# A change to a kernel

A Trainium2 kernel in Tile for eight cores. Each change is traced through the code before it is run; then its result is given, and at the end why.

## The inputs

From the reference program:

~~~python
kernel_name = 'mk_xattn_seq_d1_seqx_r2_5455ae'
~~~

The reference program's inputs, by name, type and shape, before any split over the cores:

~~~text
x: bfloat16 [32, 512, 512]
ctx_1024: bfloat16 [32, 77, 512]
L0_xattn_Wq: bfloat16 [512, 1024]
L0_xattn_bq: bfloat16 [1024]
L0_xattn_Wk: bfloat16 [512, 1024]
L0_xattn_bk: bfloat16 [1024]
L0_xattn_Wv: bfloat16 [512, 1024]
L0_xattn_bv: bfloat16 [1024]
L0_xattn_Wo: bfloat16 [1024, 512]
L0_xattn_bo: bfloat16 [512]
L0_xattn_ln_gamma: bfloat16 [512]
L0_xattn_ln_beta: bfloat16 [512]
~~~

## The kernel

This version passes the check below.

~~~python
from concourse import bass, mybir
from concourse.libnrt import (
    CoreAddress,
    get_dma_mask_from_physical,
    logical_to_physical_core_id,
)
from concourse.kernels.custom_comms.mesh import tile_mesh_allgather_device
from concourse.masks import make_identity
F32 = mybir.dt.float32
BF16 = mybir.dt.bfloat16
AF = mybir.ActivationFunctionType
ALU = mybir.AluOpType
AX = mybir.AxisListType
ET = mybir.EngineType
NC = 8
NB = 4
S = 512
D = 512
T = 77
H = 16
DH = 64
HD = H * DH
KT = D // 128
EPS = 1e-5
N_ARMS = 512
P_LIMIT = 2.0**56
R_LIMIT = 2.0**39
TINY = 2.0**-62
P_ = "L0_xattn_"
def input_shard_spec():
    ax = ("core_a", "core_b", "hbm")
    return {"x": (ax, None, None), "ctx_1024": (ax, None, None)}
def kernel(tc, ins, outs):
    nc = tc.nc
    out = outs[0]
    x, ctx = ins["x"], ins["ctx_1024"]
    Wq, Wk, Wv, Wo = (ins[P_ + n] for n in ("Wq", "Wk", "Wv", "Wo"))
    bq, bk, bv, bo = (ins[P_ + n] for n in ("bq", "bk", "bv", "bo"))
    gam, bet = ins[P_ + "ln_gamma"], ins[P_ + "ln_beta"]
    from contextlib import ExitStack
    with ExitStack() as es:
        cst = es.enter_context(tc.tile_pool(name="cst", bufs=1))
        landp = es.enter_context(tc.tile_pool(name="land", bufs=1))
        drp = es.enter_context(tc.tile_pool(name="landd", bufs=1, space=bass.MemoryType.DRAM))
        nc.scalar.preload_act_table_set("natural_log_exp_and_others")
        CN = NB * T
        x_sb = [cst.tile([128, 4, D], BF16, name=f"x{b}") for b in range(NB)]
        ctx_sb = cst.tile([128, 3, D], BF16, name="ctx_sb")
        wq_sb = [cst.tile([128, KT, 512], BF16, name=f"wq{i}") for i in range(2)]
        wk_sb = [cst.tile([128, KT, 512], BF16, name=f"wk{i}") for i in range(2)]
        wv_sb = [cst.tile([128, KT, 512], BF16, name=f"wv{i}") for i in range(2)]
        wo_sb = cst.tile([128, 8, D], BF16, name="wo")
        vrow = cst.tile([24, 128], BF16, name="vrow")
        bvb = cst.tile([128, HD], BF16, name="bvb")
        bob = cst.tile([128, D], BF16, name="bob")
        cflat = ctx[:, :, :].rearrange("b t d -> (b t) d")
        def xload(b):
            nc.sync.dma_start(out=x_sb[b][:], in_=x[b].rearrange("(p j) d -> p j d", j=4))
        def wload(dst, src, i):
            nc.sync.dma_start(
                out=dst[i][:], in_=src[:, i * 512 : (i + 1) * 512].rearrange("(k p) n -> p k n", p=128)
            )
        for i in (0, 2, 1):
            r1 = min(CN, (i + 1) * 128)
            nc.sync.dma_start(out=ctx_sb[: r1 - i * 128, i, :], in_=cflat[i * 128 : r1, :])
        for h in range(2):
            nc.sync.dma_start(
                out=x_sb[0][:, 2 * h : 2 * h + 2, :],
                in_=x[0].rearrange("(p j) d -> p j d", j=4)[:, 2 * h : 2 * h + 2, :],
            )
        nc.scalar.dma_start(out=vrow[16:20, :], in_=gam[:].rearrange("(k p) -> k p", p=128))
        nc.scalar.dma_start(out=vrow[20:24, :], in_=bet[:].rearrange("(k p) -> k p", p=128))
        nc.scalar.dma_start(out=vrow[8:16, :], in_=bk[:].rearrange("(k p) -> k p", p=128))
        nc.scalar.dma_start(out=vrow[0:8, :], in_=bq[:].rearrange("(k p) -> k p", p=128))
        wload(wk_sb, Wk, 0)
        wload(wv_sb, Wv, 0)
        wload(wq_sb, Wq, 0)
        nc.sync.dma_start(out=bvb[:], in_=bv[:].partition_broadcast(128))
        wload(wk_sb, Wk, 1)
        xload(1)
        wload(wq_sb, Wq, 1)
        wload(wv_sb, Wv, 1)
        nc.sync.dma_start(out=bob[:], in_=bo[:].partition_broadcast(128))
        wo_v = Wo[:, :].rearrange("(g j f i) n -> f j i g n", g=4, j=4, f=2, i=32)
        wo_d = wo_sb[:].rearrange("p (g f) n -> f p g n", f=2)
        for j in range(4):
            for f in range(2):
                nc.sync.dma_start(out=wo_d[f, 32 * j : 32 * j + 32], in_=wo_v[f, j])
        xload(2)
        xload(3)
        wrm = cst.tile([128, 512], BF16, name="wrm")
        nc.vector.memset(wrm[:], 0.5)
        ident = cst.tile([128, 128], BF16, name="ident")
        make_identity(nc, ident[:])
        ones = cst.tile([128, 32], BF16, name="ones")
        nc.gpsimd.memset(ones[:], 1.0)
        vecf = cst.tile([128, 24], F32, name="vecf")
        epst = cst.tile([128, 1], F32, name="epst")
        nc.gpsimd.memset(epst[:], EPS)
        accP = cst.tile([128, NB * 8], F32, name="accP")
        accR = cst.tile([128, NB * 4 + 1], F32, name="accR")
        nc.gpsimd.memset(accP[:], 0.0)
        tiny = cst.tile([128, 1], F32, name="tiny")
        nc.gpsimd.memset(tiny[:], TINY)
        NF = NB * 12 + 1
        ok = cst.tile([128, NF], BF16, name="ok")
        ok_all = cst.tile([128, NC, NF], BF16, name="ok_all")
        cnt = cst.tile([1, 2], F32, name="cnt")
        flag = cst.tile([1, 1], mybir.dt.int32, name="flag")
        mvc = cst.tile([128, 3, 2], F32, name="mvc")
        nc.gpsimd.memset(mvc[:], 1.0)
        kT = [cst.tile([128, CN], BF16, name=f"kT{m}") for m in range(8)]
        xcT = cst.tile([128, KT, CN], BF16, name="xcT")
        vflat = [cst.tile([min(128, CN - i * 128), HD], BF16, name=f"vf{i}") for i in range(3)]
        v_sb = [vflat[0]] + [cst.tile([T, HD], BF16, name=f"v{b}") for b in range(1, NB)]
        chunks = [(b, 2 * h, 2, 0, D) for b in range(2) for h in range(2)]
        chunks += [(2, j, 1, 0, D) for j in range(4)] + [(3, 0, 1, 0, D)]
        chunks += [(3, j, 1, c, D // 2) for j in (1, 2, 3) for c in (0, D // 2)]
        K_LOC = 8
        land = []
        for k, (b, j0, nj, c0, ncol) in enumerate(chunks):
            if b < 2:
                land.append(drp.tile([7, 128, nj * ncol], BF16, name=f"land{k}"))
            else:
                land.append(landp.tile([128, 7, nj * ncol], BF16, name=f"land{k}"))
        def slot(k, i):
            return land[k][i, :, :] if chunks[k][0] < 2 else land[k][:, i, :]
        wkp = es.enter_context(tc.tile_pool(name="work", bufs=2))
        pmm = es.enter_context(tc.tile_pool(name="pmm", bufs=2, space=bass.MemoryType.PSUM))
        pss = es.enter_context(tc.tile_pool(name="pss", bufs=2, space=bass.MemoryType.PSUM))
        pav = es.enter_context(tc.tile_pool(name="pav", bufs=1, space=bass.MemoryType.PSUM))
        es2 = es.enter_context(ExitStack())
        cc = es2.enter_context(
            tc.collective(
                replica_groups=[list(range(NC))],
                shared_outs=[t[:] for t in land] + [ok_all[:]],
                sems=len(chunks) + 2,
            )
        )
        res = {}
        def send(k, src):
            b, j0, nj, c0, ncol = chunks[k]
            js, cs = slice(j0, j0 + nj), slice(c0, c0 + ncol)
            for arm in tc.SwitchCoreId([ET.Pool, ET.SP], n=N_ARMS):
                rank = arm.logical % NC
                base = arm.logical - rank
                node = arm.node_id_4
                r0 = logical_to_physical_core_id(base, node)
                if rank == 0:
                    if k == 0:
                        cc.wait_entry_barrier(synchronizes=[])
                    inc = 0
                    for r in range(1, NC):
                        inc += get_dma_mask_from_physical(logical_to_physical_core_id(base + r, node), r0).bit_count()
                    nc.sync.dma_start(out=out[b].rearrange("(p j) d -> p j d", j=4)[:, js, cs], in_=src)
                    cc.wait_inc(cc.sems[k], inc, acquire=[land[k][:]])
                    dst = out[:, :, :].rearrange("(c b) (p j) d -> b p c j d", c=NC, j=4)
                    if b < 2:
                        for c in range(1, NC):
                            nc.sync.dma_start(
                                out=dst[b, :, c, js, cs], in_=slot(k, c - 1).rearrange("p (j d) -> p j d", d=ncol)
                            )
                    else:
                        nc.sync.dma_start(
                            out=dst[b, :, 1:, js, cs].rearrange("p c j d -> p c (j d)"), in_=land[k][:]
                        )
                else:
                    to = CoreAddress.from_physical(r0)
                    mask = get_dma_mask_from_physical(arm.pa.phys, r0)
                    cc.remote_dma(
                        slot(k, rank - 1),
                        src.rearrange("p j d -> p (j d)"),
                        remote_sem=cc.sems[k],
                        pid=to.pnc,
                        routing_id=to.rid,
                        dma_engine_mask=mask,
                        local_sem=cc.sems[len(chunks) + 1] if k >= K_LOC else None,
                    )
                    if k == len(chunks) - 1:
                        cc.wait_inc(
                            cc.sems[len(chunks) + 1],
                            (len(chunks) - K_LOC) * mask.bit_count(),
                            acquire_for_writing=[res[i][:] for i in range(K_LOC, len(chunks))],
                            block_collective=True,
                        )
        es2.enter_context(tc.manual_schedule(engines={ET.PE, ET.Activation, ET.DVE}))
        NU = 4 * NB
        lnst = {}
        def ln_stats(key, i, ap, n, nt=4):
            if key not in lnst:
                st = wkp.tile([128, nt, 6], F32, name=f"st_{key}", tag="st")
                mv = mvc if key == "c" else wkp.tile([128, nt, 2], F32, name=f"mv_{key}", tag="mv")
                rs = wkp.tile([128, nt], F32, name=f"rs_{key}", tag="rs")
                lnst[key] = (st, mv, rs, [])
            st, mv, rs, _ = lnst[key]
            nc.vector.bn_stats(st[:n, i, :], ap)
            nc.vector.bn_aggr(mv[:n, i, :], st[:n, i, :])
        def ln_rstd(key):
            st, mv, rs, _ = lnst[key]
            nc.scalar.activation(rs[:], mv[:, :, 1], AF.Ln, bias=epst[:])
            nc.scalar.activation(rs[:], rs[:], AF.Exp, scale=-0.5)
        def ln_norm(key, i, ap, n):
            st, mv, rs, xns = lnst[key]
            xn = wkp.tile([128, D], BF16, name=f"xn_{key}{i}", tag="xn", bufs=8)
            nc.vector.tensor_scalar(xn[:n, :], ap, mv[:n, i, 0:1], rs[:n, i : i + 1], ALU.subtract, ALU.mult)
            xns.append((xn, n))
        def act_stats(key, i, ap, n):
            mv = lnst[key][1]
            nm = wkp.tile([128, 1], F32, name=f"nm_{key}{i}", tag="nm")
            junk = wkp.tile([128, D], BF16, name=f"ju_{key}{i}", tag="ju", bufs=1)
            nc.scalar.activation(junk[:n], ap, AF.Identity, scale=-(D**-1.5), accum_out=nm[:n])
            nc.scalar.activation(junk[:n], ap, AF.Square, bias=nm[:n], scale=D**-0.5, accum_out=mv[:n, i, 1:2])
            nc.gpsimd.tensor_scalar(mv[:n, i, 0:1], nm[:n], -(D**0.5), None, ALU.mult)
        def x_stats(b, j):
            ln_stats(f"x{b}", j, x_sb[b][:, j, :], 128)
        def x_norm(b, j):
            ln_norm(f"x{b}", j, x_sb[b][:, j, :], 128)
            nc.gpsimd.tensor_tensor(x_sb[b][:, j, :], x_sb[b][:, j, :], bob[:], ALU.add)
        def transp(xns, dst, ks, name, pool, tag, eng):
            pt = pool.tile([128, len(ks), 512], BF16, name=f"pt_{name}{ks[0]}", tag=tag)
            for i, k in enumerate(ks):
                off = 0
                for xn, n in xns:
                    nc.tensor.transpose(pt[:, i, off : off + n], xn[:n, k * 128 : (k + 1) * 128], ident[:n, :n])
                    off += n
            for i, k in enumerate(ks):
                g_, b_ = vecf[:, 16 + k : 17 + k], vecf[:, 20 + k : 21 + k]
                if eng == "act":
                    nc.scalar.activation(dst[:, k, :off], pt[:, i, :off], AF.Identity, bias=b_, scale=g_)
                else:
                    nc.vector.tensor_scalar(dst[:, k, :off], pt[:, i, :off], g_, b_, ALU.mult, ALU.add)
        xsT, qT, pT, oT = {}, {}, {}, {}
        def xT(b, ks, eng):
            if ks[0] == 0:
                xsT[b] = wkp.tile([128, KT, S], BF16, name=f"xsT{b}", tag="xsT")
            transp(lnst[f"x{b}"][3], xsT[b], ks, f"x{b}", pav, f"o{ks[0] // 2}", eng)
        def bank(name, where):
            pool = {"mm": pmm, "s": pss}.get(where, pav)
            return pool.tile([128, 512], F32, name=name, tag=where)
        def kproj(m, eng="dve", where="mm"):
            ps = bank(f"kps{m}", where)
            w = wk_sb[m // 4]
            for k in range(KT):
                nc.tensor.matmul(
                    ps[:, :CN],
                    w[:, k, (m % 4) * 128 : (m % 4 + 1) * 128],
                    xcT[:, k, :],
                    start=k == 0,
                    stop=k == KT - 1,
                )
            bias = vecf[:, 8 + m : 9 + m]
            if eng == "act":
                nc.scalar.activation(kT[m][:], ps[:, :CN], AF.Identity, bias=bias)
            else:
                nc.vector.tensor_scalar(kT[m][:], ps[:, :CN], bias, None, ALU.add)
        def vproj(i, n, where="mm"):
            r0, r1 = i * 128, min(CN, (i + 1) * 128)
            cs = slice(n * 512, (n + 1) * 512)
            ps = bank(f"vps{i}{n}", where)
            for k in range(KT):
                nc.tensor.matmul(
                    ps[: r1 - r0, :], xcT[:, k, r0:r1], wv_sb[n][:, k, :], start=k == 0, stop=k == KT - 1
                )
            nc.vector.tensor_tensor(vflat[i][:, cs], ps[: r1 - r0, :], bvb[: r1 - r0, cs], ALU.add)
            for b in range(1, NB):
                lo, hi = max(r0, b * T), min(r1, (b + 1) * T)
                if lo < hi:
                    nc.sync.dma_start(out=v_sb[b][lo - b * T : hi - b * T, cs], in_=vflat[i][lo - r0 : hi - r0, cs])
        def unit(u):
            b, g = divmod(u, 4)
            if b < NB - 1:
                return b, 0, S, [[2 * g], [2 * g + 1]]
            return b, 128 * g, 128, [[0, 1, 2, 3], [4, 5, 6, 7]]
        def qproj(u, q2, where="mm"):
            b, t0, nt, prs = unit(u)
            ps = bank(f"qps{u}{q2}", where)
            qT[u, q2] = wkp.tile([128, S], BF16, name=f"qT{u}{q2}", tag="qT", bufs=4)
            for i, p in enumerate(prs[q2]):
                w = wq_sb[p // 4]
                c = slice(i * nt, (i + 1) * nt)
                for k in range(KT):
                    nc.tensor.matmul(
                        ps[:, c],
                        w[:, k, (p % 4) * 128 : (p % 4 + 1) * 128],
                        xsT[b][:, k, t0 : t0 + nt],
                        start=k == 0,
                        stop=k == KT - 1,
                    )
            n, p0 = len(prs[q2]), prs[q2][0]
            if n == 1:
                bias = vecf[:, p0 : p0 + 1]
                if q2 and u % 4:
                    nc.scalar.activation(qT[u, q2][:], ps[:], AF.Identity, bias=bias)
                else:
                    nc.vector.tensor_scalar(qT[u, q2][:], ps[:], bias, None, ALU.add)
            else:
                nc.vector.tensor_tensor(
                    qT[u, q2][:].rearrange("p (i t) -> p i t", i=n),
                    ps[:].rearrange("p (i t) -> p i t", i=n),
                    vecf[:, p0 : p0 + n].unsqueeze(2).to_broadcast([128, n, nt]),
                    ALU.add,
                )
        def scores(u):
            b, t0, nt, prs = unit(u)
            pT[u] = wkp.tile([T, 4, S], BF16, name=f"pT{u}", tag="pT", bufs=3)
            for q2 in range(2):
                sp = pss.tile([T, 2, S], F32, name=f"s{u}{q2}", tag="s")
                for i, p in enumerate(prs[q2]):
                    c = slice(i * nt, (i + 1) * nt)
                    for a in range(2):
                        nc.tensor.matmul(
                            sp[:, a, c],
                            kT[p][64 * a : 64 * a + 64, b * T : (b + 1) * T],
                            qT[u, q2][64 * a : 64 * a + 64, c],
                            start=True,
                            stop=True,
                        )
                n = 2 * u + q2
                nc.scalar.activation(
                    pT[u][:, 2 * q2 : 2 * q2 + 2, :], sp[:], AF.Exp, scale=0.125, accum_out=accP[:T, n : n + 1]
                )
        def head_cols(u):
            b, t0, nt, prs = unit(u)
            heads = []
            for q2 in range(2):
                for i, p in enumerate(prs[q2]):
                    for a in range(2):
                        heads.append((2 * p + a, pT[u][:, 2 * q2 + a, i * nt : (i + 1) * nt]))
            g0 = min(h for h, _ in heads) // 4
            return [(h, h % 4, slice((h // 4 - g0) * nt, (h // 4 - g0 + 1) * nt), src) for h, src in heads]
        def av(u):
            b, t0, nt, prs = unit(u)
            hc = head_cols(u)
            pd = pmm.tile([128, S], F32, name=f"pd{u}", tag="mm")
            for h, j, c, src in hc:
                nc.tensor.matmul(pd[32 * j : 32 * j + 32, c], ones[:T, :], src, start=True, stop=True)
            lr = wkp.tile([128, S], F32, name=f"lr{u}", tag="lr")
            cols = [slice(0, S)] if u < NU - 1 else [slice(0, S // 2), slice(S // 2, S)]
            for i, c in enumerate(cols):
                nc.scalar.activation(lr[:, c], pd[:, c], AF.Ln, bias=tiny[:])
                nc.scalar.activation(lr[:, c], lr[:, c], AF.Exp, scale=-1.0, accum_out=accR[:, u + i : u + i + 1])
            pos = []
            for f in range(2):
                po = pav.tile([128, S], F32, name=f"po{u}{f}", tag=f"o{f}")
                pos.append(po)
                for h, j, c, src in hc:
                    c0 = h * DH + 32 * f
                    nc.tensor.matmul(
                        po[32 * j : 32 * j + 32, c], v_sb[b][:T, c0 : c0 + 32], src, start=True, stop=True
                    )
                oT[u, f] = wkp.tile([128, S], BF16, name=f"oT{u}{f}", tag="oT", bufs=20)
            for c in cols:
                for f in range(2):
                    nc.vector.tensor_tensor(oT[u, f][:, c], pos[f][:, c], lr[:, c], ALU.mult)
        def oproj(k, i):
            b, j0, nj, n0, ncol = chunks[k]
            j = j0 + i
            if i == 0:
                if k < K_LOC:
                    res[k] = wkp.tile([128, nj, ncol], BF16, name=f"res{k}", tag="res", bufs=4)
                else:
                    res[k] = cst.tile([128, nj, ncol], BF16, name=f"res{k}")
            ps = pmm.tile([128, 512], F32, name=f"ops{k}{i}", tag="mm")
            act = k == len(chunks) - 3
            for m in range(8):
                g, f = divmod(m, 2)
                if b < NB - 1:
                    src = oT[4 * b + g, f][:, j * 128 : (j + 1) * 128]
                else:
                    src = oT[4 * b + j, f][:, g * 128 : (g + 1) * 128]
                w = wo_sb[:, 2 * g + f, n0 : n0 + ncol]
                nc.tensor.matmul(ps[:, :ncol], src, w, start=m == 0, stop=m == 7 and not act)
            xr = x_sb[b][:, j, n0 : n0 + ncol]
            if act:
                nc.tensor.matmul(ps[:, :ncol], ident[:], xr, start=False, stop=True)
                nc.scalar.activation(res[k][:, i, :], ps[:, :ncol], AF.Identity)
            else:
                nc.vector.tensor_tensor(res[k][:, i, :], ps[:, :ncol], xr, ALU.add)
            if i == nj - 1:
                send(k, res[k][:])
        def flags_send():
            nc.vector.tensor_scalar(ok[:, : NB * 8], accP[:], P_LIMIT, None, ALU.is_le)
            nc.vector.tensor_scalar(ok[:, NB * 8 :], accR[:], R_LIMIT, None, ALU.is_le)
            inc = cc.remote_dma_broadcast_einops(
                ok_all[:], ok[:], remote_sem=cc.sems[len(chunks)], repeat="R p f -> S p R f"
            )
            cc.wait_inc(cc.sems[len(chunks)], inc, acquire=[ok_all[:]])
        def flags_reduce():
            pf = pmm.tile([1, 512], F32, name="pf", tag="mm")
            nc.tensor.matmul(
                pf[:, : NC * NF], ones[:, :1], ok_all[:].rearrange("p r f -> p (r f)"), start=True, stop=True
            )
            nc.vector.tensor_reduce(cnt[:, 0:1], pf[:, : NC * NF], AX.X, ALU.add)
            nc.vector.tensor_scalar(flag[:], cnt[:, 0:1], 128.0 * NC * NF - 0.5, None, ALU.is_lt)
        ctiles = [(ctx_sb[: min(128, CN - i * 128), i, :], min(128, CN - i * 128)) for i in range(3)]
        ln_stats("c", 0, *ctiles[0], 3)
        act_stats("c", 2, *ctiles[2])
        ln_stats("c", 1, *ctiles[1], 3)
        ln_rstd("c")
        x_stats(0, 0)
        act_stats("x0", 3, x_sb[0][:, 3, :], 128)
        wz = pmm.tile([128, 512], F32, name="warm", tag="mm")
        for i in range(14):
            nc.tensor.matmul(wz[:], wrm[:, :128], wrm[:], start=True, stop=True)
        pv = pmm.tile([128, 24], BF16, name="pv", tag="mm")
        nc.tensor.transpose(pv[:], vrow[:], ident[:24, :24])
        for i, (ap, n) in enumerate(ctiles):
            ln_norm("c", i, ap, n)
        nc.vector.tensor_copy(vecf[:], pv[:])
        for k in range(KT):
            pool, tag = (pav, f"o{k}") if k < 2 else (pss, "s")
            transp(lnst["c"][3], xcT, [k], "c", pool, tag, ["dve", "act"][k % 2])
        x_stats(0, 1)
        x_stats(0, 2)
        kproj(0, "dve")
        ln_rstd("x0")
        for j in range(4):
            x_norm(0, j)
        kproj(1, "act")
        kproj(2, "act", "s")
        kproj(3, "act", "s")
        xT(0, [0, 1], "dve")
        xT(0, [2, 3], "act")
        vproj(0, 0)
        qproj(0, 0)
        qproj(0, 1)
        kproj(4)
        oq = [(k, i) for k in range(len(chunks)) for i in range(chunks[k][2])]
        n_o = [0] * 4 + [1] * 8 + [3, 2, 0, 3, 3]
        hooks = {}
        for nb in range(1, NB):
            u0 = 4 * (nb - 1)
            stat_at = [(u0 - 1, "E") if u0 else (0, "A"), (u0, "B"), (u0, "C"), (u0, "E")]
            norm_at = [(u0 + 1, "B"), (u0 + 1, "C"), (u0 + 1, "E"), (u0 + 1, "E")]
            for j in range(4):
                hooks.setdefault(stat_at[j], []).append((x_stats, (nb, j)))
                hooks.setdefault(norm_at[j], []).append((x_norm, (nb, j)))
            hooks.setdefault((u0 + 1, "A"), []).append((ln_rstd, (f"x{nb}",)))
        v_at = {1: (0, 1), 3: (1, 1), 4: (2, 0), 7: (2, 1)}
        def hook(u, p):
            for f, args in hooks.pop((u, p), []):
                f(*args)
        for u in range(NU + 1):
            b, g = divmod(u, 4)
            nxt = b + 1 if b + 1 < NB else None
            if u:
                av(u - 1)
            if u < NU:
                scores(u)
            hook(u, "A")
            if nxt and g == 3:
                for _ in range(n_o[u]):
                    oproj(*oq.pop(0))
            if u + 1 < NU:
                qproj(u + 1, 0)
                hook(u, "B")
                q1 = "o0"
                if u == 0:
                    kproj(5, "act", "o0")
                    q1 = "mm"
                if u in v_at:
                    vproj(*v_at[u], "o0")
                    q1 = "o1"
                if nxt and g == 2:
                    xT(nxt, [0, 1], "dve")
                    q1 = "mm"
                qproj(u + 1, 1, q1)
                hook(u, "C")
                if nxt and g == 2:
                    xT(nxt, [2, 3], "act")
            if u == 0:
                kproj(6, "dve", "o1")
            if u == 1:
                kproj(7)
            if u == 2:
                vproj(1, 0)
            if not (nxt and g == 3):
                for i in range(n_o[u]):
                    if u == NU and i == n_o[u] - 1:
                        flags_send()
                    oproj(*oq.pop(0))
            hook(u, "E")
        assert not hooks and not oq
        flags_reduce()
        es2.close()
        bad = nc.values_load(flag[0:1, 0:1], min_val=0, max_val=1)
        with tc.If(bad != 0):
            mine = drp.tile([NB, S, D], BF16, name="fb_mine")
            every = drp.tile([NC, NB, S, D], BF16, name="fb_all")
            for b in range(NB):
                key = f"f{b}"
                xr = [wkp.tile([128, 2, D], BF16, name=f"fx{b}{h}", tag="res", bufs=4) for h in range(2)]
                xv = x[b].rearrange("(p j) d -> p j d", j=4)
                for h in range(2):
                    nc.sync.dma_start(out=xr[h][:], in_=xv[:, 2 * h : 2 * h + 2, :])
                for j in range(4):
                    ln_stats(key, j, xr[j // 2][:, j % 2, :], 128)
                ln_rstd(key)
                for j in range(4):
                    ln_norm(key, j, xr[j // 2][:, j % 2, :], 128)
                xs = wkp.tile([128, KT, S], BF16, name=f"fxsT{b}", tag="xsT")
                for ks in ([0, 1], [2, 3]):
                    transp(lnst[key][3], xs, ks, key, pav, f"o{ks[0] // 2}", "dve")
                fo = {}
                for g in range(4):
                    pt = wkp.tile([T, 4, S], BF16, name=f"fp{b}{g}", tag="pT", bufs=3)
                    for q2 in range(2):
                        p = 2 * g + q2
                        ps = pmm.tile([128, S], F32, name=f"fq{b}{p}", tag="mm")
                        for k in range(KT):
                            nc.tensor.matmul(
                                ps[:],
                                wq_sb[p // 4][:, k, (p % 4) * 128 : (p % 4 + 1) * 128],
                                xs[:, k, :],
                                start=k == 0,
                                stop=k == KT - 1,
                            )
                        q = wkp.tile([128, S], BF16, name=f"fqT{b}{p}", tag="qT", bufs=4)
                        nc.vector.tensor_scalar(q[:], ps[:], vecf[:, p : p + 1], None, ALU.add)
                        for a in range(2):
                            for j in range(4):
                                nm = f"{b}{p}{a}{j}"
                                c = slice(j * 128, (j + 1) * 128)
                                sp = pmm.tile([128, 512], F32, name=f"fs{nm}", tag="mm")
                                nc.tensor.matmul(
                                    sp[:, :T],
                                    q[64 * a : 64 * a + 64, c],
                                    kT[p][64 * a : 64 * a + 64, b * T : (b + 1) * T],
                                    start=True,
                                    stop=True,
                                )
                                sm = wkp.tile([128, 4], F32, name=f"fm{nm}", tag="fm")
                                nc.vector.tensor_reduce(sm[:, 0:1], sp[:, :T], AX.X, ALU.max)
                                nc.vector.tensor_scalar(sm[:, 1:2], sm[:, 0:1], -0.125, None, ALU.mult)
                                e = wkp.tile([128, T], BF16, name=f"fe{nm}", tag="fe")
                                nc.scalar.activation(
                                    e[:], sp[:, :T], AF.Exp, bias=sm[:, 1:2], scale=0.125, accum_out=sm[:, 2:3]
                                )
                                nc.vector.reciprocal(sm[:, 3:4], sm[:, 2:3])
                                en = wkp.tile([128, T], BF16, name=f"fn{nm}", tag="fn")
                                nc.vector.tensor_scalar(en[:], e[:], sm[:, 3:4], None, ALU.mult)
                                tp = pss.tile([T, 128], BF16, name=f"ft{nm}", tag="s")
                                nc.tensor.transpose(tp[:], en[:], ident[:])
                                nc.vector.tensor_copy(pt[:, 2 * q2 + a, c], tp[:])
                    for f in range(2):
                        po = pav.tile([128, S], F32, name=f"fpo{b}{g}{f}", tag=f"o{f}")
                        for j in range(4):
                            c0 = (4 * g + j) * DH + 32 * f
                            nc.tensor.matmul(
                                po[32 * j : 32 * j + 32, :], v_sb[b][:T, c0 : c0 + 32], pt[:, j, :], start=True, stop=True
                            )
                        fo[g, f] = wkp.tile([128, S], BF16, name=f"fo{b}{g}{f}", tag="oT", bufs=20)
                        nc.vector.tensor_copy(fo[g, f][:], po[:])
                for h in range(2):
                    r = wkp.tile([128, 2, D], BF16, name=f"fr{b}{h}", tag="res", bufs=4)
                    for i in range(2):
                        j = 2 * h + i
                        ps = pmm.tile([128, 512], F32, name=f"fops{b}{j}", tag="mm")
                        for m in range(8):
                            nc.tensor.matmul(
                                ps[:],
                                fo[m // 2, m % 2][:, j * 128 : (j + 1) * 128],
                                wo_sb[:, m, :],
                                start=m == 0,
                                stop=m == 7,
                            )
                        nc.vector.tensor_tensor(r[:, i, :], ps[:], x_sb[b][:, j, :], ALU.add)
                    nc.sync.dma_start(
                        out=mine[b].rearrange("(p j) d -> p j d", j=4)[:, 2 * h : 2 * h + 2, :], in_=r[:]
                    )
            tile_mesh_allgather_device(tc, every[:], mine[:], replica_groups=[list(range(NC))])
            for c in range(NC):
                nc.sync.dma_start(out=out[c * NB : (c + 1) * NB], in_=every[c])
~~~

## The check

Each version is built for the chip and then run in the instruction-level simulator with its race detector on. The run must end, and the outputs must be finite and agree with the reference within bounds. A version can fail by a data race, a semaphore race, a deadlock, NaN or inf, wrong values, a read of memory that it has not written, or a refusal by the build. The simulator fills memory that was never written with NaN and refuses most reads of bytes that still belong to an earlier tile. Tile gives a tile its slot at its first write; tiles of one tag take their slots in the order in which the code first writes them, while other ready work may be reordered; a deadlock over slots is found when the kernel is built. The race detector takes semaphore waits and drains, with what follows from them, as order. Queue order serves between TensorE's matmuls and transposes, except in the row-tile case below; on another engine it does not order a compute instruction's write after an earlier compute instruction's read, whatever the distance. It also counts as data races, when nothing orders them, two engines on one PSUM bank and 32-partition quadrant, reads included; two matmuls from different row tiles of one tiling mode into one bank and quadrant; and two Pool instructions in which different Q7 cores both read or both write the same 16 partitions, the cores being counted from each operand's start partition. A wait on an engine's compute instruction covers its earlier compute instructions. Most reads of SBUF or PSUM bytes last written under another tensor's name are refused, padding included.

## Change 1, to the kernel above

~~~diff
--- before.py
+++ after.py
@@ -68,11 +68,11 @@
                 out=x_sb[0][:, 2 * h : 2 * h + 2, :],
                 in_=x[0].rearrange("(p j) d -> p j d", j=4)[:, 2 * h : 2 * h + 2, :],
             )
-        nc.scalar.dma_start(out=vrow[16:20, :], in_=gam[:].rearrange("(k p) -> k p", p=128))
-        nc.scalar.dma_start(out=vrow[20:24, :], in_=bet[:].rearrange("(k p) -> k p", p=128))
-        nc.scalar.dma_start(out=vrow[8:16, :], in_=bk[:].rearrange("(k p) -> k p", p=128))
-        nc.scalar.dma_start(out=vrow[0:8, :], in_=bq[:].rearrange("(k p) -> k p", p=128))
+        nc.sync.dma_start(out=vrow[16:20, :], in_=gam[:].rearrange("(k p) -> k p", p=128))
+        nc.sync.dma_start(out=vrow[20:24, :], in_=bet[:].rearrange("(k p) -> k p", p=128))
         wload(wk_sb, Wk, 0)
+        nc.sync.dma_start(out=vrow[8:16, :], in_=bk[:].rearrange("(k p) -> k p", p=128))
+        nc.sync.dma_start(out=vrow[0:8, :], in_=bq[:].rearrange("(k p) -> k p", p=128))
         wload(wv_sb, Wv, 0)
         wload(wq_sb, Wq, 0)
         nc.sync.dma_start(out=bvb[:], in_=bv[:].partition_broadcast(128))
@@ -186,24 +186,25 @@
         es2.enter_context(tc.manual_schedule(engines={ET.PE, ET.Activation, ET.DVE}))
         NU = 4 * NB
         lnst = {}
-        def ln_stats(key, i, ap, n, nt=4):
+        def ln_stats(key, i, ap, n, nt=4, aggr=True):
             if key not in lnst:
                 st = wkp.tile([128, nt, 6], F32, name=f"st_{key}", tag="st")
                 mv = mvc if key == "c" else wkp.tile([128, nt, 2], F32, name=f"mv_{key}", tag="mv")
                 rs = wkp.tile([128, nt], F32, name=f"rs_{key}", tag="rs")
-                lnst[key] = (st, mv, rs, [])
+                lnst[key] = (st, mv, rs, {})
             st, mv, rs, _ = lnst[key]
             nc.vector.bn_stats(st[:n, i, :], ap)
-            nc.vector.bn_aggr(mv[:n, i, :], st[:n, i, :])
+            if aggr:
+                nc.vector.bn_aggr(mv[:n, i, :], st[:n, i, :])
         def ln_rstd(key):
             st, mv, rs, _ = lnst[key]
             nc.scalar.activation(rs[:], mv[:, :, 1], AF.Ln, bias=epst[:])
             nc.scalar.activation(rs[:], rs[:], AF.Exp, scale=-0.5)
-        def ln_norm(key, i, ap, n):
+        def ln_norm(key, i, ap, n, eng=None):
             st, mv, rs, xns = lnst[key]
             xn = wkp.tile([128, D], BF16, name=f"xn_{key}{i}", tag="xn", bufs=8)
-            nc.vector.tensor_scalar(xn[:n, :], ap, mv[:n, i, 0:1], rs[:n, i : i + 1], ALU.subtract, ALU.mult)
-            xns.append((xn, n))
+            (eng or nc.vector).tensor_scalar(xn[:n, :], ap, mv[:n, i, 0:1], rs[:n, i : i + 1], ALU.subtract, ALU.mult)
+            xns[i] = (xn, n)
         def act_stats(key, i, ap, n):
             mv = lnst[key][1]
             nm = wkp.tile([128, 1], F32, name=f"nm_{key}{i}", tag="nm")
@@ -213,14 +214,14 @@
             nc.gpsimd.tensor_scalar(mv[:n, i, 0:1], nm[:n], -(D**0.5), None, ALU.mult)
         def x_stats(b, j):
             ln_stats(f"x{b}", j, x_sb[b][:, j, :], 128)
-        def x_norm(b, j):
-            ln_norm(f"x{b}", j, x_sb[b][:, j, :], 128)
+        def x_norm(b, j, eng=None):
+            ln_norm(f"x{b}", j, x_sb[b][:, j, :], 128, eng)
             nc.gpsimd.tensor_tensor(x_sb[b][:, j, :], x_sb[b][:, j, :], bob[:], ALU.add)
         def transp(xns, dst, ks, name, pool, tag, eng):
             pt = pool.tile([128, len(ks), 512], BF16, name=f"pt_{name}{ks[0]}", tag=tag)
             for i, k in enumerate(ks):
                 off = 0
-                for xn, n in xns:
+                for _, (xn, n) in sorted(xns.items()):
                     nc.tensor.transpose(pt[:, i, off : off + n], xn[:n, k * 128 : (k + 1) * 128], ident[:n, :n])
                     off += n
             for i, k in enumerate(ks):
@@ -393,9 +394,11 @@
             nc.vector.tensor_reduce(cnt[:, 0:1], pf[:, : NC * NF], AX.X, ALU.add)
             nc.vector.tensor_scalar(flag[:], cnt[:, 0:1], 128.0 * NC * NF - 0.5, None, ALU.is_lt)
         ctiles = [(ctx_sb[: min(128, CN - i * 128), i, :], min(128, CN - i * 128)) for i in range(3)]
-        ln_stats("c", 0, *ctiles[0], 3)
+        for i in range(2):
+            ln_stats("c", i, *ctiles[i], 3, aggr=False)
         act_stats("c", 2, *ctiles[2])
-        ln_stats("c", 1, *ctiles[1], 3)
+        for i in range(2):
+            nc.vector.bn_aggr(mvc[:, i, :], lnst["c"][0][:, i, :])
         ln_rstd("c")
         x_stats(0, 0)
         act_stats("x0", 3, x_sb[0][:, 3, :], 128)
@@ -412,9 +415,10 @@
             transp(lnst["c"][3], xcT, [k], "c", pool, tag, ["dve", "act"][k % 2])
         x_stats(0, 1)
         x_stats(0, 2)
-        kproj(0, "dve")
+        kproj(0, "act")
         ln_rstd("x0")
-        for j in range(4):
+        x_norm(0, 3, nc.gpsimd)
+        for j in range(3):
             x_norm(0, j)
         kproj(1, "act")
         kproj(2, "act", "s")
@@ -454,13 +458,13 @@
             if u + 1 < NU:
                 qproj(u + 1, 0)
                 hook(u, "B")
-                q1 = "o0"
+                q1 = "mm" if g == 3 or u == NU - 2 else "o0"
                 if u == 0:
                     kproj(5, "act", "o0")
                     q1 = "mm"
                 if u in v_at:
                     vproj(*v_at[u], "o0")
-                    q1 = "o1"
+                    q1 = "mm" if g == 3 else "o1"
                 if nxt and g == 2:
                     xT(nxt, [0, 1], "dve")
                     q1 = "mm"
~~~

### Trace

1. The diff in its order:
   - Four `vrow` loads move from `nc.scalar` to `nc.sync`, the bk and bq ones behind `wload(wk_sb, Wk, 0)`.
   - `ln_stats` gains `aggr`, and `lnst[key][3]` becomes a dict.
   - `ln_norm` and `x_norm` gain `eng`, and `xns[i] = (xn, n)` replaces the append.
   - `transp` walks `sorted(xns.items())`.
   - The context statistics run two `bn_stats`, then `act_stats`, then two `bn_aggr` on full rows of `mvc`.
   - `kproj(0)` is evacuated by ScalarE.
   - `x_norm(0, 3, nc.gpsimd)` comes first, then j = 0, 1, 2 on VectorE.
   - `q1` becomes "mm" for g == 3 and for u == NU-2, in both branches. This touches tags mm, o0 and o1.

2. Loads. Is every row of `vrow` written before `nc.tensor.transpose(pv[:], vrow[:], ident[:24, :24])`? The rows are 16:20, 20:24, 8:16 and 0:8, together all 24, each in [k, 128] form. The transpose stands far below all four, so it depends on each. The queue of issue matters only for time, because a dependent waits on completion. No cast arises that was not there before, since the tile and sources are unchanged. This closes.

3. Context statistics. CN = 4*77 = 308, so the tiles hold 128, 128 and 52 rows. `ln_stats("c", 0, ..., aggr=False)` creates the entry, so `act_stats("c", 2, ...)` finds `lnst["c"][1]`, which is `mvc`. Does `nc.vector.bn_aggr(mvc[:, i, :], lnst["c"][0][:, i, :])` read unwritten rows of `st`? For i = 0 and 1, n is 128, so `st[:128, i, :]` was filled by `bn_stats`. Index 2 of `st` is never read. Rows 52:128 of `mvc[:, 2, :]` hold the memset 1.0. `ln_rstd("c")` then reads three variances per partition, all written: two by VectorE, one by ScalarE's `accum_out`. The mean of index 2 comes from the Pool multiply, which the later `ln_norm` depends on. Closed by the row count 128.

4. Dict order. For x0 the insertion order is 3, 0, 1, 2. Would the transposed columns be permuted? `for _, (xn, n) in sorted(xns.items())` compares distinct integer keys first, so it yields 0, 1, 2, 3 and offsets 0, 128, 256, 384. For "c" the offsets are 0, 128, 256 and end at 308. The fallback's `transp(lnst[key][3], xs, ks, ...)` goes through the same loop with keys 0 to 3. No other reader of the list remains.

5. The `xn` slots. The tag has 8 buffers. First writes in code order: c0, c1, c2, x03, x00, x01, x02, which is seven slots. x1's first tile takes the eighth; x1's second reuses c0's, whose readers are the context transposes, long past. Can the Pool write of `xn_x03` preceding VectorE's `xn_x00` make a cycle? The Pool write needs `rs` from `ln_rstd("x0")` and `mv`, both produced by earlier code on ScalarE, VectorE and Pool. None of these waits on x00, x01 or x02. No cycle.

6. The new Pool instruction. `(eng or nc.vector).tensor_scalar(xn[:n, :], ap, mv[:n, i, 0:1], rs[:n, i : i + 1], ALU.subtract, ALU.mult)` has bf16 SBUF input and output and two fp32 [128, 1] scalars. No operand is in PSUM, which the Trainium skill forbids to GpSimd. All start at partition 0, so core k serves partitions 16k to 16k+15 in every operand; no two cores meet on the same 16 partitions. Whether Pool takes pointer scalars in this op the Trainium skill does not say. The kernel already uses `nc.gpsimd.tensor_scalar` with an immediate.

7. Its neighbour on Pool. The next Pool instruction for j = 3 is `nc.gpsimd.tensor_tensor(x_sb[b][:, j, :], x_sb[b][:, j, :], bob[:], ALU.add)`, which overwrites what the norm reads. In the old version the reader was on VectorE. Does anything order this write after the read, now that both are on Pool and queue order does not count? The dependency is an ordinary write-after-read on one tile, x_sb[0], recorded from the access history, and Tile emits the semaphores for such dependencies, same engine or not; `bn_stats` followed by `bn_aggr` on `st` rests on that already. No critical section surrounds it. ScalarE's earlier reads in `act_stats("x0", 3, ...)` precede `ln_rstd("x0")`, whose result the Pool norm awaits. The Pool multiply that writes `mv[:, 3, 0:1]` is likewise a tracked read-after-write. The remaining doubt is whether the adjacent same-engine wait is emitted; the generated waits are not printed.

8. `kproj(0, "act")`. ScalarE reads `ps[:, :308]` with `bias = vecf[:, 8:9]`, as kproj(1) does with `vecf[:, 9:10]`. `vecf` is copied by VectorE before. The order on ScalarE becomes the kproj(0) evacuation, `ln_rstd("x0")`, then kproj(1). kproj(0) needs xcT, whose writers are the four earlier `transp` calls. `ln_rstd("x0")` needs VectorE's x_stats(0, 1) and (0, 2), which do not wait on kproj. No ring forms.

9. PSUM tags. mm has two banks, s has two slots of two banks, o0 and o1 one each: 2 + 4 + 2 = 8 banks, unchanged. Can a second "mm" projection hold a slot that its own release needs?
   - u = 3: av(2) takes pd, read by Ln within av. n_o[3] = 0. qproj(4, 0) takes mm, evacuated by VectorE at once; vproj(1, 1) takes o0; qproj(4, 1) takes the slot pd left.
   - u = 7: oproj takes mm and evacuates, qproj(8, 0) and qproj(8, 1) follow, vproj(2, 1) in o0 between.
   - u = 11: the same without vproj.
   - u = 14: pd15's predecessor pd13, then qproj(15, 0) and qproj(15, 1), then oproj.
   Every reader of an mm tile stands before the next-but-one allocation on its in-order engine. u = 15 makes no qproj.

10. Contents of those banks. For units up to 11 a qproj writes all 512 columns with start on k == 0. For units 12 to 15 four groups of 128 columns run one after another in one bank, each stopped before the next starts. The evacuation reads 512 written columns. K is 128 in each, so no row tiles differ. For q1 in u = 1 and u = 4 the branch still gives "o1", and u = 2, 6, 10 still end at "mm".

11. Weighing. No shape, index or slot count breaks. The riskiest new access is the Pool overwrite of `x_sb[0][:, 3, :]` directly behind the Pool norm that reads it; Tile's tracked write-after-read on that tile closes it. A lesser doubt is the legality of two pointer scalars on Pool. The forecast is a pass, with a data race on that overwrite as the first alternative.

Verdict before the run: it passes the check (chance of passing: 82 in 100).

### Result

The version passed the check.

## Why change 1 passed

A near version was refused by the build:

~~~text
AssertionError: tensor_scalar on nc.gpsimd: op0=add and op1=pow must each be one of bypass, add, subtract, mult, max, min, is_equal, is_gt, is_ge, is_le, is_lt, the Pool engine's TENSOR_SCALAR op set (neuron-cc: NCC_IXCG966 "Instruction engine check failed (Pool)"; a bit-vector op pair is a Vector-engine-only form there, NCC_IBIR766). not_equal and the bit-vector ops run on nc.vector.tensor_scalar; divide, pow, mod and abs_max on neither engine's tensor_scalar
~~~

From that version to this one:

~~~diff
--- before.py
+++ after.py
@@ -197,9 +197,6 @@
             if aggr:
                 nc.vector.bn_aggr(mv[:n, i, :], st[:n, i, :])
-        def ln_rstd(key, eng="act"):
+        def ln_rstd(key):
             st, mv, rs, _ = lnst[key]
-            if eng == "pool":
-                nc.gpsimd.tensor_scalar(rs[:], mv[:, :, 1], EPS, -0.5, ALU.add, ALU.pow)
-                return
             nc.scalar.activation(rs[:], mv[:, :, 1], AF.Ln, bias=epst[:])
             nc.scalar.activation(rs[:], rs[:], AF.Exp, scale=-0.5)
@@ -403,5 +400,5 @@
         for i in range(2):
             nc.vector.bn_aggr(mvc[:, i, :], lnst["c"][0][:, i, :])
-        ln_rstd("c", "pool")
+        ln_rstd("c")
         x_stats(0, 0)
         act_stats("x0", 3, x_sb[0][:, 3, :], 128)
@@ -420,5 +417,5 @@
         x_stats(0, 2)
         kproj(0, "act")
-        ln_rstd("x0", "pool")
+        ln_rstd("x0")
         x_norm(0, 3, nc.gpsimd)
         for j in range(3):
~~~

The place most easily broken is the x0 tile that now goes through Pool. `x_norm(0, 3, nc.gpsimd)` issues `tensor_scalar` on Pool with `ALU.subtract, ALU.mult` and two [128, 1] scalars, and the next Pool instruction overwrites its input `x_sb[0][:, 3, :]` by adding `bob`.

Legality: the near version's message lists what Pool's `tensor_scalar` takes as op0 and op1. `subtract` and `mult` are in that list; `pow` is not. The near version was refused at `nc.gpsimd.tensor_scalar(rs[:], mv[:, :, 1], EPS, -0.5, ALU.add, ALU.pow)`. Here `ln_rstd` keeps only the ScalarE pair `AF.Ln` with `bias=epst[:]` and `AF.Exp` with `scale=-0.5`, so no Pool instruction carries `pow`. That rule comes from the message.

Order: Tile tracks the write after the read on `x_sb[0]` and generates the wait; the generated semaphores are not printed, and the pass shows no race.

Column order: the insertion order 3, 0, 1, 2 is undone by `sorted(xns.items())`, so the transposes land at offsets 0, 128, 256, 384.

The projections moved to "mm" keep two one-bank slots, each evacuated before its slot is taken again. A chip run of this version: not run.

The trace in hindsight. The forecast was right. Steps 4, 6 and 7 decided it: sorted order, the Pool operands, and the overwrite behind the Pool norm.

Step 9 is false at "u = 14: pd15's predecessor pd13, then qproj(15, 0) and qproj(15, 1), then oproj": at u = 14 `av(u - 1)` allocates pd13 itself, pd15 comes at u = 16 after pd14, and `n_o[14]` is 0, so no oproj is issued at u = 14. The slots still work out. Step 1 is false in saying that u == NU-2 gives "mm" in both branches: only the first assignment of `q1` tests it, and the one under `if u in v_at` tests g == 3 alone. This has no effect, because 14 is not in `v_at`.

The result settles step 6's doubt, whether Pool takes two pointer scalars in this op, as far as build and simulator go. Step 6 left the op pair untested; the message's list contains both ops. Step 7 rested on generated waits that are not printed.

To carry over. When a `tensor_scalar` moves to Pool, check op0 and op1 against Pool's op set as well as operand memory, and check that a later in-place Pool write to its input is a tracked dependency.
